# A change to a kernel

A Trainium2 kernel in raw Bass. Each change is traced through the code before it is run; then its result is given, and at the end why.

## The inputs

From the reference program:

~~~python
kernel_name = 'mk_gnn_resnorm_d2_gnn_r8_2baa54'
~~~

The reference program's inputs, by name, type and shape:

~~~text
x: float32 [12500, 128]
src: int32 [412500]
dst: int32 [412500]
edge_attr_4: float32 [412500, 4]
edge_attr_64: float32 [412500, 64]
node_vec1: float32 [12500, 1]
L0_gnn_W1: float32 [128, 128]
L0_gnn_b1: float32 [128]
L0_gnn_W2: float32 [128, 128]
L0_gnn_b2: float32 [128]
L1_gnn_W_sc0: float32 [32, 32]
L1_gnn_W_sc1: float32 [32, 32]
L1_gnn_W_l1_0: float32 [32, 32]
L1_gnn_W_l1_1: float32 [32, 32]
L1_gnn_W_fc1: float32 [64, 64]
L1_gnn_W_fc2: float32 [64, 128]
L1_gnn_W_l2_A0: float32 [32, 32]
L1_gnn_W_l2_B0: float32 [32, 32]
L1_gnn_W_l2_C1: float32 [32, 32]
L1_gnn_W_l2_D1: float32 [32, 32]
L1_gnn_W_l3_A: float32 [32, 1]
L1_gnn_W_l3_B: float32 [32, 1]
~~~

## The kernel

This version passes the check below. Parts that the changes do not touch are left out, as marked.

~~~python
from contextlib import ExitStack
import numpy as np
import concourse.bass as bass
from concourse import mybir
from concourse.alu_op_type import AluOpType as ALU
ACT = mybir.ActivationFunctionType
AX = mybir.AxisListType
F32 = mybir.dt.float32
BF16 = mybir.dt.bfloat16
I32 = mybir.dt.int32
I16 = mybir.dt.int16
F16 = mybir.dt.float16
U8 = mybir.dt.uint8
F32R = mybir.dt.float32r
P = 128
# ... lines 16 to 18 left out
MUL = 32
# ... lines 20 to 22 left out
T = 8
GE = P * T
NG = -(-E // GE)
SLOTS = 8
FAR = 1 << 14
TC = -(-NG // P)
QB = 4
WIDE = P // 2
LAST = (NB + 1) * P - WIDE
# ... lines 32 to 48 left out
UNIT = 4
UNITS_OF = P // UNIT
UBANKS = 2
URING = 3
# ... lines 53 to 58 left out
SPAN = 2 * BLK
# ... lines 60 to 64 left out
USLOTS = 3
# ... lines 66 to 94 left out
def staged_steps(engine, stages, slots=2):
# ... lines 96 to 116 left out
def later(g, n):
    return not isinstance(g, int) or g >= n
# ... lines 119 to 125 left out
        self.engine, self.c = engine, c
# ... lines 127 to 135 left out
class Constants:
    def __init__(self, nc, ctx, c, w):
        self.c, self.w, self.n_loads = c, w, 0
        def sb(name, shape, dt=F32):
            return ctx.enter_context(nc.sbuf_tensor(name, shape, dt))
# ... lines 141 to 159 left out
        self.cleared = sem("weights_cleared")
        self.made = sem("masks_made")
    def make_iotas(self, pool):
        pool.iota(self.iota_i[:], [[1, P]], base=0, channel_multiplier=0).then_inc(self.iotas, 1)
        pool.iota(self.col_i[:], [[1, 1]], base=0, channel_multiplier=1).then_inc(self.iotas, 1)
        pool.iota(self.vec_i[:], [[1, 3], [3, MUL]], base=MUL, channel_multiplier=-1).then_inc(self.iotas, 1)
        pool.iota(self.quad_i[:], [[-MUL, 4]], base=0, channel_multiplier=1).then_inc(self.iotas, 1)
    def load(self, sp):
# ... lines 168 to 187 left out
        sp.wait_ge(self.cleared, 1)
        load(self.l3[0:MUL, 0:1], w["L1_gnn_W_l3_A"])
        load(self.l3[0:MUL, 1:2], w["L1_gnn_W_l3_B"])
        for i in range(2):
            half = slice(ES * i, ES * (i + 1))
            load(c.w_fc1[half, half], w["L1_gnn_W_fc1"])
            for to, at in enumerate((0, 2, 1, 3)):
                load(c.w_fc2[half, P * i + MUL * to:P * i + MUL * (to + 1)],
                     w["L1_gnn_W_fc2"][:, MUL * at:MUL * (at + 1)])
    def make_masks(self, dve):
# ... lines 198 to 200 left out
        dve.memset(c.w_fc2[:], 0.0).then_inc(self.cleared, 1)
        dve.memset(c.one_row[:], 1.0)
        dve.wait_ge(self.iotas, 4)
        dve.tensor_copy(c.iota[:], self.iota_i[:]).then_inc(self.made, 1)
# ... lines 205 to 208 left out
        dve.tensor_scalar(c.ident[:], c.iota[:], self.col[:, 0:1], None, ALU.is_equal)
        dve.tensor_reduce(self.vec_mask[:], self.vec_hit[:], AX.X, ALU.add).then_inc(self.made, 1)
# ... lines 211 to 233 left out
class BoundsTable:
    def __init__(self, nc, ctx, c, dst_groups, bounds_dram, base_dram):
        self.nc = nc
        self.c, self.dst_groups, self.bounds_dram, self.base_dram = c, dst_groups, bounds_dram, base_dram
        def sb(name, shape, dt=F32):
            return ctx.enter_context(nc.sbuf_tensor(name, shape, dt))
# ... lines 240 to 247 left out
        self.base = sb("bt_base", [P, TC])
# ... lines 249 to 255 left out
    def store(self, sp):
        c = self.c
        sp.wait_ge(self.step, 6)
        with self.nc.allow_non_contiguous_dma(reason="a table of a few numbers per partition"):
            sp.dma_start(self.bounds_dram.rearrange("(c p) e -> p c e", p=P), self.bounds[:]).then_inc(self.moved, 16)
            sp.dma_start(self.base_dram.rearrange("(c p) -> p c", p=P), self.base[:]).then_inc(self.moved, 16)
        sp.wait_ge(self.moved, 32)
        sp.dma_start(c.bounds[:], self.bounds_dram.rearrange("(a g) e -> a (g e)", a=1)).then_inc(self.moved, 16)
        sp.dma_start(c.base[:], self.base_dram.partition_broadcast(P)).then_inc(self.moved, 16)
        sp.wait_ge(self.moved, 64)
    def work_out(self, dve):
# ... lines 267 to 277 left out
        dve.tensor_copy(self.base[:], self.least[:]).then_inc(self.step, 1)
        dve.wait_ge(self.step, 3)
        dve.tensor_scalar(self.bounds[:, :, 1], self.most_in[:], 1.0, None, ALU.add).then_inc(self.step, 1)
def find_rows(nc, c, w, coarse, fine, dst_groups, node_vec, bounds_dram, base_dram, row_i, own):
    ctx = ExitStack()
    with ctx:
# ... lines 284 to 289 left out
        def sb(n, shape, dt=F32):
            return ctx.enter_context(nc.sbuf_tensor("w_" + n, shape, dt))
# ... lines 292 to 311 left out
        with nc.Block() as block:
# ... lines 313 to 324 left out
            def _(pool):
                pool.iota(first_i[:], [[OWN, WP]], base=0, channel_multiplier=0).then_inc(iotas, 1)
                pool.iota(own_i[:], [[OWN * P, JG], [1, OWN]], base=0, channel_multiplier=OWN).then_inc(iotas, 1)
# ... lines 328 to 335 left out
            def _(dve):
# ... lines 337 to 356 left out
                for k in range(OWN):
                    last = dve.tensor_tensor(
                        near_lt[:, :, k, :], near_f[:],
                        own[:].rearrange("p (j k) -> p j k", k=OWN)[:, :, k:k + 1].to_broadcast([P, JG, FINE]),
# ... lines 361 to 363 left out
                dve.tensor_reduce(near[:], near_lt[:], AX.X, ALU.add).then_inc(made, 1)
                dve.wait_ge(made, 5)
                dve.tensor_tensor(row_i[:].rearrange("p (j k) -> p j k", k=OWN), near[:],
                                  quad_f[:, :, None].to_broadcast([P, JG, OWN]), ALU.add).then_inc(rows_ready, 1)
# ... lines 368 to 382 left out
def count_edges(nc, c, pairs_of_edges, row_i, own, degree_dram, a_dram):
    ctx = ExitStack()
    with ctx:
        def sb(n, shape, dt=F32):
            return ctx.enter_context(nc.sbuf_tensor("a_" + n, shape, dt))
# ... lines 388 to 413 left out
        sums = [ctx.enter_context(nc.psum_tensor(f"a_sums{i}", [P, UNIT, 256], F32)) for i in range(URING)]
        over_d = ctx.enter_context(nc.psum_tensor("a_over_d", [P, 512], F32))
        turned = ctx.enter_context(nc.psum_tensor("a_turned", [P, 2, 2 * P], F32))
# ... lines 417 to 423 left out
        LINKS = 2
        with nc.Block() as block:
            @block.gpsimd
            def _(pool):
                pool.iota(key_i[:], [[1, KEYS]], base=0, channel_multiplier=0).then_inc(iotas, 1)
                pool.iota(shift_i[:], [[1, 1]], base=-SLOT, channel_multiplier=1).then_inc(iotas, 1)
# ... lines 430 to 455 left out
            def _(dve):
                dve.memset(ones[:], 1.0)
                dve.tensor_copy(lo_tab[:], c.iota[:])
# ... lines 459 to 463 left out
                dve.tensor_scalar(shift[:], upper[:], float(HI), float(MISS), ALU.mult, ALU.add).then_inc(tables, 1)
                dve.wait_ge(tables, 3)
                def split_pair(m):
# ... lines 467 to 473 left out
                    dve.tensor_tensor(hit[:, b], of[:, :, :, 1],
                                      own[:, 2 * m:2 * m + 2, None].to_broadcast([P, 2, SLOT]), ALU.is_equal
                                      ).then_inc(taken, 1)
                    dve.wait_ge(chain, m * LINKS + 1)
                    dve.tensor_copy(lo[:, b], lo_i[:, b]).then_inc(chain, 1)
                    dve.wait_ge(taken, m + 1)
                    dve.scalar_tensor_tensor(key[:, b], hit[:, b], float(-MISS), hi_i[:, b], ALU.mult, ALU.add
                                             ).then_inc(split, 1)
                    dve.tensor_reduce(degree[:, 2 * m:2 * m + 2], hit[:, b], AX.X, ALU.add).then_inc(degree_ready, 1)
                def make_hot(n):
# ... lines 484 to 487 left out
                    for hot, tab, of, cols in ((lo_hot, lo_tab, lo_pair, P), (key_hot, key_tab, key_pair, KEYS)):
                        halves = [P, BATCH, cols // 2, 2]
                        last = dve.tensor_tensor(
                            hot[:, n % 2].rearrange("p s (l k) -> p s l k", k=2),
                            tab[:].rearrange("p (l k) -> p l k", k=2)[:, None].to_broadcast(halves),
                            of[:, m % 3, here, None, :].to_broadcast(halves), ALU.is_equal)
# ... lines 494 to 503 left out
                dve.tensor_reduce(total[:], degree[:], AX.X, ALU.add).then_inc(total_ready, 1)
                dve.wait_ge(all_ready, 1)
                dve.tensor_scalar(c.ok[:], turned[:, 0, 0:1], float(E), None, ALU.is_equal).then_inc(made, 1)
                dve.wait_ge(made, 1)
                dve.tensor_scalar(c.ok_far[:], c.ok[:], float(4 * FAR), None, ALU.mult)
                dve.tensor_scalar(slow[:], c.ok[:], float(1 - NG), float(NG), ALU.mult, ALU.add).then_inc(made, 1)
# ... lines 510 to 512 left out
                dve.tensor_reduce(c.out_degree[:], over_d[:, 0:HI * UNIT].rearrange("p (h d) -> p h d", d=UNIT),
                                  AX.X, ALU.add)
            @block.tensor
            def _(pe):
                def turn(m):
                    pe.wait_ge(chain, (m + 1) * LINKS)
# ... lines 519 to 521 left out
                    pe.transpose(turned[:, 0, 0:P], lo[:, m % 2].rearrange("p h e -> p (h e)"), c.ident[:])
                    pe.transpose(turned[:, 1, 0:P], key[:, m % 2].rearrange("p h e -> p (h e)"), c.ident[:]
# ... lines 524 to 535 left out
                for u in range(ALL):
# ... lines 537 to 541 left out
                    for i in range(UNIT):
                        n = u * UNIT + i
                        mm = pe.matmul(sums[u % URING][:, i, 0:KEYS], lo_hot[:, n // BATCH % 2, n % BATCH],
# ... lines 545 to 554 left out
                pe.matmul(turned[:, 0, 0:1], ones[:], total[:], start=True, stop=True).then_inc(all_ready, 1)
            @block.scalar
            def _(act):
                def keep(m):
# ... lines 559 to 561 left out
                    act.activation(lo_pair[:, m % 3], turned[:, 0, 0:P, None].to_broadcast([P, P, 2]), ACT.Copy)
                    act.activation(key_pair[:, m % 3], turned[:, 1, 0:P, None].to_broadcast([P, P, 2]), ACT.Identity,
# ... lines 564 to 567 left out
                for u in range(ALL):
# ... lines 569 to 573 left out
                    act.activation(
                        a_sb[:, m % 2].rearrange("p h (g d) -> p h g d", g=2)[:, :, :, at * UNIT:(at + 1) * UNIT],
                        sums[u % URING][:, :, 0:KEYS].rearrange("p d (g h) -> p h g d", g=2), ACT.Copy
# ... lines 577 to 579 left out
def norm_degrees(nc, c, edges, degree_dram):
    ctx = ExitStack()
    with ctx:
        def sb(n, shape, dt=F32):
            return ctx.enter_context(nc.sbuf_tensor("s_" + n, shape, dt))
        def sem(n):
            return ctx.enter_context(nc.semaphore("s_" + n))
# ... lines 587 to 599 left out
        turned = ctx.enter_context(nc.psum_tensor("s_turned", [P, 512], F32))
# ... lines 601 to 603 left out
        LINKS = 3
# ... lines 605 to 608 left out
        with nc.Block() as block:
# ... lines 610 to 620 left out
            def _(dve):
                dve.tensor_scalar(degree[:, 0], c.out_degree[:], c.ok[:, 0:1], None, ALU.mult)
                dve.wait_ge(turned_ready, 1)
                dve.tensor_scalar(degree[:, 1], turned[:, 0:NB], c.ok[:, 0:1], None, ALU.mult).then_inc(done, 1)
                dve.wait_ge(done, 1)
                dve.sem_inc(group_past, 1)
                with groups(dve, "dve") as g:
# ... lines 628 to 632 left out
                    dve.wait_ge(chain, dve.snap(g * LINKS + 1))
                    dve.tensor_scalar(hi[:].rearrange("p k t -> p (k t)"), hi_i[:], c.ok_far[:, 0:1], None, ALU.add
                                      ).then_inc(chain, 1)
                    dve.tensor_copy(lo[:].rearrange("p k t -> p (k t)"), lo_i[:])
                    dve.wait_ge(chain, dve.snap(g * LINKS + 2))
                    dve.tensor_tensor(hi[:], hi[:], far[:, None, :].to_broadcast([P, 2, T]), ALU.add).then_inc(chain, 1)
                    dve.wait_ge(chain, dve.snap(g * LINKS + 3))
                    for k in range(2):
                        dve.tensor_tensor(hot_lo[:, k], c.iota[:, None, 0:P].to_broadcast([P, T, P]),
                                          lo[:, k, :, None].to_broadcast([P, T, P]), ALU.is_equal)
                        last = dve.tensor_tensor(hot_hi[:, k], c.iota[:, None, 0:HI].to_broadcast([P, T, HI]),
                                                 hi[:, k, :, None].to_broadcast([P, T, HI]), ALU.is_equal)
                    last.then_inc(hot_ready, 1)
                    dve.wait_ge(counts_ready, dve.snap(g + 1))
                    dve.tensor_tensor(degree[:], degree[:], counts[:, :, 0:HI], ALU.add).then_inc(group_past, 1)
# ... lines 648 to 655 left out
            def _(pe):
                pe.wait_ge(landed, 16)
                pe.transpose(turned[:, 0:NB], rows[:], c.ident[0:NB, 0:NB]).then_inc(turned_ready, 1)
# ... lines 659 to 669 left out
def convolve_counts(nc, c, name, table, a_dram, acc, scaled=None):
    ctx = ExitStack()
    with ctx:
        def sb(n, shape, dt=F32):
            return ctx.enter_context(nc.sbuf_tensor(f"{name}_{n}", shape, dt))
        def sem(n):
            return ctx.enter_context(nc.semaphore(f"{name}_{n}"))
# ... lines 677 to 680 left out
        wide = [sb(f"wide_{n}", [P, USLOTS, 2, SPAN], F32R) for n in ("act", "dve")]
        sums = [ctx.enter_context(nc.psum_tensor(f"{name}_sums{i}", [P, SPAN], F32)) for i in range(2)]
# ... lines 683 to 685 left out
        cleared, ready, lead_ready, part0, part1, sums_kept = [
            sem(n) for n in ("cleared", "ready", "lead_ready", "part0", "part1", "sums_kept")]
# ... lines 688 to 702 left out
        def widen(n, unit):
# ... lines 704 to 707 left out
            return (wide[unit % 2][:, slot, 0:h].rearrange("p h (b d) -> p b h d", b=2)[:, 0:k],
                    raw[:, n % ASLOTS, 0:k, h0:h0 + h, :])
        with nc.Block() as block:
            @block.sync
            def _(sp):
                def load_x(i):
# ... lines 714 to 718 left out
                    if i == NHC - 1:
                        sp.wait_ge(cleared, 1)
# ... lines 721 to 740 left out
            def _(act):
                def take_lead(i):
                    slot = i % XSLOTS
                    if scaled is not None:
                        act.wait_ge(ready, i + 1)
                        for p, s, to in rows(scaled, i):
                            act.dma_start(to, x[p, slot, s]).then_inc(kept[slot], 16)
                    act.wait_ge(lead_ready, i + 1)
                    act.activation(parts[:, 0, i * HCH:(i + 1) * HCH], lead[:].bitcast(F32), ACT.Copy
                                   ).then_inc(part0, 1)
                def keep(s):
                    act.wait_ge(dve_used, 2 * (s + 1) * NHC)
                    g, past = 4 * s, 4 * s + 2 * blocks_of(s)
                    while g < past:
# ... lines 755 to 757 left out
                        mul = act.activation(by_own[:, j, k:k + some],
                                             sums[s % 2][:, at:at + some * P].rearrange("p (k q) -> p k q", q=P),
                                             ACT.Copy, scale=c.ok[:, 0:1])
                        g += some
                    mul.then_inc(sums_kept, 1)
                for n in range(NSPAN * NHC):
# ... lines 764 to 766 left out
                    for k in range(2):
# ... lines 768 to 770 left out
                        to, of = widen(n, 2 * k)
                        act.activation(to, of, ACT.Copy).then_inc(act_wide, 1)
# ... lines 773 to 776 left out
            def _(dve):
                dve.memset(flat[:, NB * P:(NB + 1) * P], 0.0)
                def scale(i):
                    slot = i % XSLOTS
                    if i == NHC - 1:
# ... lines 782 to 785 left out
                        dve.memset(x[:, slot, HCH - 1, :], 0.0).then_inc(cleared, 1)
                    dve.wait_ge(x_landed[slot], rows_of_slot(i))
                    if scaled is not None:
                        dve.tensor_tensor(x[:, slot], x[:, slot],
                                          c.dout[:, i * HCH:(i + 1) * HCH, None].to_broadcast([P, HCH, D]), ALU.mult
                                          ).then_inc(ready, 1)
                def take_lead(i):
                    if i == NHC - 1:
                        dve.wait_ge(cleared, 1)
# ... lines 795 to 805 left out
                scale(0)
                for n in range(NSPAN * NHC):
                    if n < NHC:
                        take_lead(n)
                        if n + 1 < NHC:
                            scale(n + 1)
                        take_rest(n)
                    dve.wait_ge(raw_landed[n % ASLOTS], n // ASLOTS * 16 + 16)
                    for k in range(2):
# ... lines 815 to 817 left out
                        to, of = widen(n, 2 * k + 1)
                        dve.tensor_copy(to, of).then_inc(dve_wide, 1)
            @block.tensor
            def _(pe):
                for s in range(NSPAN):
                    if s >= 2:
                        pe.wait_ge(sums_kept, s - 1)
                    for i in range(NHC):
# ... lines 826 to 830 left out
                        for unit, k in enumerate(UNITS):
                            due = 2 * n + unit // 2
                            pe.wait_ge((act_wide, dve_wide)[unit % 2], due + 1)
                            for j in range(k):
                                for part in range(2):
                                    cols = blocks_of(s) * BLK
                                    mm = pe.matmul(sums[s % 2][:, 0:cols], parts[:, part, h],
                                                   wide[unit % 2][:, due % USLOTS, j, 0:cols],
# ... lines 839 to 841 left out
def convolve_rest(nc, c, name, table, edges, acc):
    ctx = ExitStack()
    with ctx:
        def sb(n, shape, dt=F32):
            return ctx.enter_context(nc.sbuf_tensor(f"{name}_{n}", shape, dt))
        def sem(n):
            return ctx.enter_context(nc.semaphore(f"{name}_{n}"))
# ... lines 849 to 852 left out
        hot = sb("hot", [P, T, WIDE])
        flat = acc[:].rearrange("p b n -> p (b n)")
        sums = ctx.enter_context(nc.psum_tensor(f"{name}_sums", [P, 512], F32))
        ends_landed, rows_landed, rel_ready, hot_ready, sums_ready, sums_added, group_past = [
            sem(n) for n in ("ends_landed", "rows_landed", "rel_ready", "hot_ready", "sums_ready", "sums_added",
# ... lines 858 to 862 left out
        with nc.Block() as block:
# ... lines 864 to 869 left out
            def _(pool):
                landed_reg = pool.alloc_register(f"{name}_pool_landed")
                with groups(pool, "pool") as g:
# ... lines 873 to 875 left out
                    for t in range(T):
# ... lines 877 to 879 left out
                        ).then_inc(rows_landed, 16)
            @block.vector
            def _(dve):
# ... lines 883 to 888 left out
                with groups(dve, "dve") as g:
                    dve.wait_ge(ends_landed, dve.snap(g * 16 + 16))
                    dve.tensor_scalar(rel[:], ends[:, T:2 * T], c.base[:, bass.ds(g, 1)], c.ok_far[:, 0:1],
                                      ALU.subtract, ALU.add).then_inc(rel_ready, 1)
                    dve.reg_add(rels, rels, 1)
                    dve.load([first, past], c.bounds[0:1, bass.ds(g * 2, 2)])
                    with dve.Fori(first, past, WIDE) as at:
                        dve.wait_ge(rel_ready, rels)
                        dve.tensor_tensor(hot[:], c.iota[:, None, 0:WIDE].to_broadcast([P, T, WIDE]),
                                          rel[:, :, None].to_broadcast([P, T, WIDE]), ALU.is_equal
# ... lines 899 to 901 left out
                        dve.tensor_scalar(rel[:], rel[:], float(-WIDE), None, ALU.add).then_inc(rel_ready, 1)
                        dve.reg_add(rels, rels, 1)
                        dve.wait_ge(sums_ready, visits)
                        there = bass.ds(dve.snap(at, min_val=0, max_val=LAST), WIDE)
                        dve.tensor_tensor(flat[:, there], flat[:, there], sums[:, 0:WIDE], ALU.add
# ... lines 907 to 910 left out
            def _(pe):
# ... lines 912 to 914 left out
                with groups(pe, "pe") as g:
                    rows_due = pe.snap(g * (16 * T) + 16 * T)
                    pe.load([first, past], c.bounds[0:1, bass.ds(g * 2, 2)])
                    with pe.Fori(first, past, WIDE):
                        pe.wait_ge(rows_landed, rows_due)
                        pe.wait_ge(hot_ready, visits)
                        for t in range(T):
                            mm = pe.matmul(sums[:, 0:WIDE], rows[:, t, :], hot[:, t, :], start=t == 0, stop=t == T - 1)
                        mm.then_inc(sums_ready, 1)
                        pe.reg_add(visits, visits, 1)
def first_nodes(nc, c, acc, table):
    ctx = ExitStack()
    with ctx:
# ... lines 928 to 931 left out
        agg_ready, prod_ready, bias_ready, made = [
            ctx.enter_context(nc.semaphore("n1_" + n)) for n in ("agg_ready", "prod_ready", "bias_ready", "made")]
        stored = [ctx.enter_context(nc.semaphore(f"n1_stored{i}")) for i in range(2)]
        with nc.Block() as block:
            @block.gpsimd
            def _(pool):
                def body(i, b, blocks):
                    if later(i, 2):
                        pool.wait_ge(made, i - 1)
                    k = len(blocks)
                    pool.tensor_tensor(bias[:, b, 0:k], c.b1[:, None, :].to_broadcast([P, k, D]),
                                       c.dout[:, bass.ds(i * QB, k), None].to_broadcast([P, k, D]),
# ... lines 944 to 946 left out
            def _(act):
                def body(i, b, blocks):
                    if later(i, 2):
                        act.wait_ge(prod_ready, i - 1)
                    act.activation(agg[:, b, 0:len(blocks)], acc[:, bass.ds(i * QB, len(blocks)), :],
                                   ACT.Copy).then_inc(agg_ready, 1)
                node_steps(act, body)
            @block.tensor
            def _(pe):
                def body(i, b, blocks):
                    pe.wait_ge(agg_ready, i + 1)
                    if later(i, 2):
# ... lines 959 to 964 left out
            def _(dve):
                def body(i, b, blocks):
                    if later(i, 2):
# ... lines 968 to 970 left out
                    for j, n in enumerate(blocks):
                        last = dve.scalar_tensor_tensor(out[0:n, b, j], prod[b][0:n, j, :],
                                                        c.dinout[0:n, bass.ds(i * QB + j, 1)], bias[0:n, b, j],
                                                        ALU.mult, ALU.add)
# ... lines 975 to 988 left out
class Norm:
    def __init__(self, nc, ctx, name):
        sb = lambda n, shape: ctx.enter_context(nc.sbuf_tensor(name + n, shape, F32))
# ... lines 992 to 1015 left out
    def take_root(self, act, i, b, blocks):
        act.wait_ge(self.var_ready, i + 1)
        if later(i, 2):
# ... lines 1019 to 1030 left out
    def apply_scaled(self, act, y, out, i, b, blocks):
        act.wait_ge(self.shift_ready, i + 1)
        for j, n in enumerate(blocks):
            last = act.activation(out[0:n, j], y[0:n, j], ACT.Identity, bias=self.shift[0:n, b, j:j + 1],
                                  scale=self.rstd[0:n, b, j:j + 1])
# ... lines 1036 to 1042 left out
def second_nodes(nc, c, x, acc, x1_dram, table, skip_dram):
    ctx = ExitStack()
    with ctx:
        def sb(n, shape):
            return ctx.enter_context(nc.sbuf_tensor("n2_" + n, shape, F32))
        def sem(n):
            return ctx.enter_context(nc.semaphore("n2_" + n))
# ... lines 1050 to 1058 left out
        turned = ctx.enter_context(nc.psum_tensor("n2_turned", [P, QB, P], F32))
        both = [ctx.enter_context(nc.psum_tensor(f"n2_both{b}", [P, QB, 2 * D], F32)) for b in range(2)]
# ... lines 1061 to 1067 left out
        with nc.Block() as block:
            @block.sync
            def _(sp):
                def load(i, slot, blocks):
                    if later(i, AHEAD):
# ... lines 1073 to 1091 left out
            def _(act):
                act.wait_ge(s.set_up, 1)
                def stage_sums(i, b, blocks):
                    if later(i, 2):
                        act.wait_ge(prod_ready, i - 1)
                    act.activation(agg[:, b, 0:len(blocks)], acc[:, bass.ds(i * QB, len(blocks)), :], ACT.Copy
                                   ).then_inc(agg_ready, 1)
                def turn(i, b, blocks):
                    act.wait_ge(turned_ready, i + 1)
                    if later(i, 2):
                        act.wait_ge(both_ready, i - 1)
                    act.activation(x1t[:, b, 0:len(blocks)], turned[:, 0:len(blocks)], ACT.Copy
                                   ).then_inc(x1t_ready, 1)
                def scale_features(i, b, blocks):
                    act.wait_ge(both_ready, i + 1)
                    if later(i, 2):
                        act.wait_ge(feat_stored[b], (i - b) * 16)
                    for j, n in enumerate(blocks):
                        last = act.activation(feat[0:n, b, j], both[b][0:n, j, :], ACT.Copy,
                                              scale=c.node_vec[0:n, bass.ds(i * QB + j, 1)])
# ... lines 1112 to 1115 left out
            def _(pe):
                def convolve(i, b, blocks):
                    pe.wait_ge(agg_ready, i + 1)
                    if later(i, 2):
# ... lines 1120 to 1123 left out
                def turn(i, b, blocks):
                    pe.wait_ge(x1_ready, i + 1)
                    if later(i, 1):
                        pe.wait_ge(x1t_ready, i)
                    for j, n in enumerate(blocks):
                        mm = pe.transpose(turned[:, j, 0:n], x1[0:n, b, j], c.ident[0:n, 0:n])
                    mm.then_inc(turned_ready, 1)
                def features(i, b, blocks):
                    pe.wait_ge(x1t_ready, i + 1)
                    if later(i, 2):
# ... lines 1134 to 1140 left out
            def _(pool):
                def add_bias(i, slot, blocks):
# ... lines 1143 to 1147 left out
                    if later(i, 2):
                        pool.wait_ge(y_ready, i - 1)
                    if blocks[-1] == P:
                        last = pool.tensor_tensor(xb[:, b], xin[:, slot], c.b2[:, None, :].to_broadcast([P, QB, D]),
                                                  ALU.add)
                    else:
                        for j, n in enumerate(blocks):
                            last = pool.tensor_tensor(xb[0:n, b, j], xin[0:n, slot, j], c.b2[0:n], ALU.add)
                    last.then_inc(xb_ready, 1)
                staged_steps(pool, [add_bias], AHEAD)
            @block.vector
            def _(dve):
                dve.memset(turned[:], 0.0)
                s.clear(dve)
                def residual(i, b, blocks):
                    dve.wait_ge(xb_ready, i + 1)
                    dve.wait_ge(prod_ready, i + 1)
                    if later(i, 2):
                        dve.wait_ge(x1_ready, i - 1)
                    for j, n in enumerate(blocks):
                        last = dve.scalar_tensor_tensor(y[0:n, b, j], prod[b][0:n, j, :],
                                                        c.din[0:n, bass.ds(i * QB + j, 1)], xb[0:n, b, j],
                                                        ALU.mult, ALU.add)
                    last.then_inc(y_ready, 1)
                    dve.wait_ge(s.set_up, 1)
                    dve.wait_ge(y_ready, i + 1)
                    s.statistics(dve, y[:, b], i, b, blocks)
                def normalise(i, b, blocks):
                    s.invert_root(dve, i, b, blocks)
                    if later(i, 2):
                        dve.wait_ge(turned_ready, i - 1)
                        dve.wait_ge(x1_stored[b], (i - b) * 8)
                    s.apply(dve, y[:, b], x1[:, b], i, b, blocks).then_inc(x1_ready, 1)
                staged_steps(dve, [residual, normalise])
def product_edges(nc, c, table, edges, attr, scalars, acc):
    ctx = ExitStack()
    with ctx:
        def sb(n, shape, dt=F32):
            return ctx.enter_context(nc.sbuf_tensor("t_" + n, shape, dt))
        def ps(n, shape=(P, 512)):
            return ctx.enter_context(nc.psum_tensor("t_" + n, list(shape), F32))
        def sem(n):
            return ctx.enter_context(nc.semaphore("t_" + n))
        ends = sb("ends", [P, SLOTS, 2 * T], I32)
        attrs = sb("attrs", [P, SLOTS, T, 4])
        scal = sb("scal", [P, SLOTS, T * ES])
# ... lines 1194 to 1201 stand in the diff
        msg_bc = sb("msg_bc", [P, 2, T, D])
# ... lines 1203 to 1210 stand in the diff
        groups_past, cleared, rel_ready, hot_ready, sums_ready, sums_added = [
            sem(n) for n in ("groups_past", "cleared", "rel_ready", "hot_ready", "sums_ready", "sums_added")]
        turned_ready, scal_t_ready, layer1_ready, hidden_ready, weight_ready, msg_ready, chain_sem = [
            sem(n) for n in ("turned_ready", "scal_t_ready", "layer1_ready", "hidden_ready", "weight_ready",
                             "msg_ready", "chain")]
        ad_ready = sem("ad_ready")
        with nc.Block() as block:
            @block.sync
            def _(sp):
                past_reg, landed_reg = sp.alloc_register("t_sp_past"), sp.alloc_register("t_sp_landed")
                def body(g, slot, r):
                    at = g * GE if not isinstance(g, int) else min(g * GE, E - GE)
                    if later(g, SLOTS):
                        past = worked_out(sp, past_reg, g - (SLOTS - 1))
                        landed = worked_out(sp, landed_reg, r * (16 * T))
                        sp.wait_ge(turned_ready, past)
                    sp.dma_start(scal[:, slot], scalars[bass.ds(at, GE), :].rearrange("(p t) e -> p (t e)", t=T)
                                 ).then_inc(loaded[slot], 16)
                    if later(g, SLOTS):
                        sp.wait_ge(groups_past, past)
                        sp.wait_ge(rows_landed[slot], landed)
                    sp.dma_start(ends[:, slot, :], edges[bass.ds(g, 1)].rearrange("a p e -> p (a e)")
                                 ).then_inc(loaded[slot], 16)
                    if later(g, SLOTS):
                        sp.wait_ge(msg_ready, past)
                    sp.dma_start(attrs[:, slot].rearrange("p t k -> p (t k)"),
                                 attr[bass.ds(at, GE), :].rearrange("(p t) e -> p (t e)", t=T)
                                 ).then_inc(loaded[slot], 16)
                split_groups(sp, body)
            @block.gpsimd
            def _(pool):
                landed_reg, past_reg = pool.alloc_register("t_pool_landed"), pool.alloc_register("t_pool_past")
                def body(g, slot, r):
                    landed = worked_out(pool, landed_reg, r * 48 + 48)
                    past = worked_out(pool, past_reg, g - (SLOTS - 1))
                    pool.wait_ge(loaded[0], 48)
                    pool.wait_ge(loaded[slot], landed)
                    if later(g, SLOTS):
                        pool.wait_ge(msg_ready, past)
                    for t in range(T):
                        pool.indirect_dma_start(
                            out=rows[:, slot, t, :], out_offset=None, in_=table,
                            in_offset=bass.IndirectOffsetOnAxis(ap=ends[:, slot, t:t + 1], axis=0),
                        ).then_inc(rows_landed[slot], 16)
                split_groups(pool, body)
            @block.scalar
            def _(act):
                def turn(g):
                    act.wait_ge(turned_ready, g + 1)
                    if later(g, 1):
                        act.wait_ge(layer1_ready, g)
                    act.activation(scal_t[:], turned[:], ACT.Copy).then_inc(scal_t_ready, 1)
                def hide(g):
                    act.wait_ge(layer1_ready, g + 1)
                    if later(g, 1):
                        act.wait_ge(weight_ready, g)
                    act.activation(hidden[:], layer1[:], ACT.Silu, scale=0.125).then_inc(hidden_ready, 1)
                def scale_ad(g, slot, r):
                    act.wait_ge(loaded[slot], r * 48 + 48)
                    if later(g, 2):
# ... lines 1271 to 1278 stand in the diff
                turn(1)
                scale_ad(0, 0, 0)
                hide(1)
                def body(g, slot, r):
                    if not isinstance(g, int) or g + 2 < NG:
                        turn(g + 2)
                    if not isinstance(g, int) or g + 1 < NG:
                        scale_ad(g + 1, (slot + 1) % SLOTS, r + (slot + 1) // SLOTS)
                    if not isinstance(g, int) or g + 2 < NG:
                        hide(g + 2)
                split_groups(act, body)
            @block.tensor
            def _(pe):
                visits = pe.alloc_register("t_pe_visits")
                bounds = Bounds(pe, "t_pe_bound", c)
                bounds.load(0, 0)
                side = pe.alloc_register("t_pe_side")
                pe.reg_mov(visits, 1)
                pe.reg_mov(side, 0)
# ... lines 1298 to 1312 stand in the diff
                    if later(g, 2):
                        pe.wait_ge(msg_ready, g - 1)
                    for j in range(T // 2):
                        mm = pe.matmul(weight[b][:, 2 * j:2 * j + 2, :], hidden[:, j * P:(j + 1) * P],
                                       c.w_fc2[:], start=True, stop=True)
                    mm.then_inc(weight_ready, 1)
                turn(0, 0, 0)
                layer_1(0)
                turn(1, 1, 0)
                layer_2(0, 0)
                layer_1(1)
                def body(g, slot, r):
                    first, past = bounds.of(slot)
                    if not isinstance(g, int) or g + 2 < NG:
                        turn(g + 2, (slot + 2) % SLOTS, r + (slot + 2) // SLOTS)
                    if not isinstance(g, int) or g + 1 < NG:
                        layer_2(g + 1, (slot + 1) % 2)
                    bounds.load_next(g, slot)
                    if not isinstance(g, int) or g + 2 < NG:
                        layer_1(g + 2)
                    msg_due = pe.snap(g + 1)
                    with pe.Fori(first, past, WIDE):
                        of = pe.snap(side, min_val=0, max_val=1)
                        pe.wait_ge(msg_ready, msg_due)
                        pe.wait_ge(hot_ready, visits)
                        for t in range(T):
                            pe.matmul(sums[:, of, 0:WIDE], msg_ad[:, slot % 2, t, :], hot[:, of, t, :],
                                      start=t == 0, stop=t == T - 1)
                        for t in range(T):
                            mm = pe.matmul(sums[:, of, WIDE:2 * WIDE], msg_bc[:, slot % 2, t, :], hot[:, of, t, :],
                                           start=t == 0, stop=t == T - 1)
                        mm.then_inc(sums_ready, 1)
                        pe.reg_mod(side, visits, 2)
                        pe.reg_add(visits, visits, 1)
                split_groups(pe, body)
# ... lines 1348 to 1354 stand in the diff
                before = dve.alloc_register("t_dve_before")
                side = dve.alloc_register("t_dve_side")
                side_before = dve.alloc_register("t_dve_side_before")
                bounds = Bounds(dve, "t_dve_bound", c)
                bounds.load(0, 0)
                dve.reg_mov(visits, 0)
                dve.reg_mov(rels, 0)
# ... lines 1362 to 1368 stand in the diff
                    of = dve.snap(side_before, min_val=0, max_val=1)
                    dve.wait_ge(sums_ready, visits)
                    dve.wait_ge(sums_added, visits)
                    dve.tensor_tensor(flat[:, :, at], flat[:, :, at],
                                      sums[:, of, 0:2 * WIDE].rearrange("p (k d) -> p k d", k=2), ALU.add
                                      ).then_inc(sums_added, 1)
# ... lines 1375 to 1406 stand in the diff
                    first, past = bounds.of(slot)
                    messages(g, slot, r)
                    dve.wait_ge(loaded[slot], r * 48 + 48)
                    dve.wait_ge(rel_ready, rels)
                    dve.tensor_scalar(rel[:], ends[:, slot, T:2 * T], c.base[:, bass.ds(g, 1)], None,
                                      ALU.subtract).then_inc(rel_ready, 1)
                    dve.reg_add(rels, rels, 1)
# ... lines 1414 to 1420 stand in the diff
                        dve.reg_add(visits, visits, 1)
                        dve.reg_add(rels, rels, 1)
                        dve.reg_mov(before, at)
                        dve.reg_mov(side_before, side)
                        dve.reg_mod(side, visits, 2)
                        dve.wait_ge(hot_ready, visits)
                        dve.tensor_scalar(rel[:], rel[:], float(-WIDE), None, ALU.add).then_inc(rel_ready, 1)
                    dve.sem_inc(groups_past, 1)
                split_groups(dve, body)
                add_sums()
def last_nodes(nc, c, acc_ad, acc_bc, x1_dram, skip_dram, out_dram):
    ctx = ExitStack()
    with ctx:
        def sb(n, shape):
            return ctx.enter_context(nc.sbuf_tensor("n3_" + n, shape, F32))
        def sem(n):
            return ctx.enter_context(nc.semaphore("n3_" + n))
        W = D + 1
        agg = sb("agg", [P, 2, 2, QB, P])
        x1 = sb("x1", [P, AHEAD, QB, D])
        skip = sb("skip", [P, AHEAD, QB, D])
        turned_skip = sb("turned_skip", [P, QB, D])
        mix = sb("mix", [P, 2, QB, D])
        y = sb("y", [P, AHEAD, QB, D])
        out = sb("out", [P, 2, QB, D])
        raw, angle, turns, whole, r1, r2, r3, fold, cos_arg, sin_arg, cos, sin, sin_vec = [
            sb(n, [P, NB]) for n in ("raw", "angle", "turns", "whole", "r1", "r2", "r3", "fold", "cos_arg",
                                     "sin_arg", "cos", "sin", "sin_vec")]
        s = Norm(nc, ctx, "n3_")
        conv = [ctx.enter_context(nc.psum_tensor(f"n3_conv{b}", [P, 2, 512], F32)) for b in range(2)]
        agg_ready, conv_ready, conv_kept, angles, trig_ready, mix_ready, y_ready, out_ready, tail = [
            sem(n) for n in ("agg_ready", "conv_ready", "conv_kept", "angles", "trig_ready", "mix_ready",
                             "y_ready", "out_ready", "tail")]
        skip_turned = sem("skip_turned")
        s.semaphores(sem)
        landed = [sem(f"landed{i}") for i in range(AHEAD)]
        stored = [sem(f"stored{i}") for i in range(2)]
        with nc.Block() as block:
            @block.sync
            def _(sp):
                def load(i, slot, blocks):
                    if later(i, AHEAD):
# ... lines 1463 to 1475 left out
            def _(act):
                def stage_sums(i, b, blocks):
                    k = len(blocks)
                    if later(i, 2):
                        act.wait_ge(conv_ready, i - 1)
                    act.activation(agg[:, b, 0, 0:k], acc_ad[:, bass.ds(i * QB, k), :], ACT.Copy)
                    act.activation(agg[:, b, 1, 0:k], acc_bc[:, bass.ds(i * QB, k), :], ACT.Copy
# ... lines 1483 to 1488 left out
                def normalise(i, slot, blocks):
                    b = slot % 2
                    if later(i, 2):
# ... lines 1492 to 1495 left out
            def _(pool):
                pool.wait_ge(trig_ready, 2)
                def mixed(i, slot, blocks):
# ... lines 1499 to 1505 left out
                    if later(i, 1):
                        pool.wait_ge(mix_ready, i)
                    for p, sl in parts:
                        rows, k = p.stop, sl.stop - sl.start
                        last = pool.tensor_tensor(
                            turned_skip[p, sl], skip[p, slot, sl],
                            cos[p, bass.ds(i * QB + sl.start, k), None].to_broadcast([rows, k, D]), ALU.mult)
                    last.then_inc(skip_turned, 1)
                    pool.wait_ge(skip_turned, i + 1)
                    if later(i, 2):
                        pool.wait_ge(y_ready, i - 1)
                    for p, sl in parts:
                        last = pool.tensor_tensor(mix[p, b, sl], turned_skip[p, sl], x1[p, slot, sl], ALU.add)
# ... lines 1519 to 1521 left out
            def _(pe):
                def body(i, b, blocks):
                    pe.wait_ge(agg_ready, i + 1)
                    if later(i, 2):
                        pe.wait_ge(conv_kept, i - 1)
                    for j, n in enumerate(blocks):
                        to = conv[b][0:n, j // 2, (j % 2) * W:(j % 2 + 1) * W]
                        pe.matmul(to, agg[:, b, 0, j, 0:n], c.w_ad[:], start=True, stop=False)
                        mm = pe.matmul(to, agg[:, b, 1, j, 0:n], c.w_bc[:], start=False, stop=True)
# ... lines 1531 to 1533 left out
            def _(dve):
# ... lines 1535 to 1551 left out
                link(2, dve.tensor_scalar(turns[:], angle[:], 1.0 / (2 * PI), ROUND, ALU.mult, ALU.add))
                link(3, dve.tensor_scalar(whole[:], turns[:], -ROUND, None, ALU.add))
                link(4, dve.scalar_tensor_tensor(r1[:], whole[:], -TAU_A, angle[:], ALU.mult, ALU.add))
                link(5, dve.scalar_tensor_tensor(r2[:], whole[:], -TAU_B, r1[:], ALU.mult, ALU.add))
                link(6, dve.scalar_tensor_tensor(r3[:], whole[:], -TAU_C, r2[:], ALU.mult, ALU.add))
                link(7, dve.scalar_tensor_tensor(fold[:], r3[:], -1.0, r3[:], ALU.mult, ALU.max))
                link(8, dve.tensor_scalar(cos_arg[:], fold[:], -1.0, PI / 2, ALU.mult, ALU.add))
# ... lines 1559 to 1561 left out
                def residual(i, slot, blocks):
                    b = slot % 2
                    dve.wait_ge(mix_ready, i + 1)
                    if later(i, AHEAD):
                        dve.wait_ge(out_ready, i - (AHEAD - 1))
                    for j, n in enumerate(blocks):
                        at = bass.ds(i * QB + j, 1)
                        last = dve.scalar_tensor_tensor(y[0:n, slot, j], acc_ad[0:n, at, :].rearrange("p a d -> p (a d)"),
                                                        sin_vec[0:n, at], mix[0:n, b, j], ALU.mult, ALU.add)
# ... lines 1571 to 1574 left out
                def normalise(i, slot, blocks):
                    if later(i, 2):
# ... lines 1577 to 1579 left out
def gnn_kernel(nc, x, edges, pairs_of_edges, coarse, fine, dst_groups, attr, scalars, node_vec, w, out):
# ... lines 1581 to 1592 left out
    with ctx:
        def sb(name, shape, dt=F32):
            return ctx.enter_context(nc.sbuf_tensor(name, shape, dt))
# ... lines 1596 to 1600 left out
        c.iota = sb("c_iota", [P, P])
# ... lines 1602 to 1610 left out
        c.base = sb("c_base", [P, TC * P])
# ... lines 1612 to 1670 left out
~~~

## The check

Each version is built for the chip and then run in the instruction-level simulator with its race detector on. The run must end, and the outputs must be finite and agree with the reference within bounds. A version can fail by a data race, a semaphore race, a deadlock, NaN or inf, wrong values, a read of memory that it has not written, or a refusal by the build. The simulator fills memory that was never written with NaN and refuses most reads of bytes that still belong to an earlier tile.

## Change 1, to the kernel above

~~~diff
--- before.py
+++ after.py
@@ -1194,8 +1194,7 @@
         rows = sb("rows", [P, SLOTS, T, D])
         scal_t = sb("scal_t", [P, T // 2 * P])
         hidden = sb("hidden", [P, T // 2 * P])
-        ad = sb("ad", [P, 2, T, 2 * MUL])
-        g0e = sb("g0e", [P, T, 3, MUL])
+        cg = sb("cg", [P, T, MUL])
         ge = sb("ge", [P, T, 3, MUL])
         dot = sb("dot", [P, T, MUL])
         msg_ad = sb("msg_ad", [P, 2, T, D])
@@ -1203,8 +1202,10 @@
         rel = sb("rel", [P, T])
         hot = sb("hot", [P, 2, T, WIDE])
         sums = ps("sums", (P, 2, 512))
-        turned = ps("turned")
-        layer1 = ps("layer1")
+        layer1 = turned = ps("turned")
+        edge = ps("edge")
+        e1 = edge[:, 0:3 * T].rearrange("p (t k) -> p t k", k=3)
+        columns = edge[:, P:P + WIDE]
         weight = [ps(f"weight{i}", (P, T, 4 * MUL)) for i in range(2)]
         loaded = [sem(f"loaded{i}") for i in range(SLOTS)]
         rows_landed = [sem(f"rows_landed{i}") for i in range(SLOTS)]
@@ -1271,8 +1272,8 @@
                         act.wait_ge(msg_ready, g - 1)
                     act.wait_ge(weight_ready, g + 1)
                     for t in range(T):
-                        mul = act.activation(ad[:, slot % 2, t], weight[slot % 2][:, t, 0:2 * MUL], ACT.Copy,
-                                             scale=attrs[:, slot, t, 0:1])
+                        ad = weight[slot % 2][:, t, 0:2 * MUL]
+                        mul = act.activation(ad, ad, ACT.Copy, scale=attrs[:, slot, t, 0:1])
                     mul.then_inc(ad_ready, 1)
                 turn(0)
                 hide(0)
@@ -1298,15 +1299,13 @@
                 def turn(g, slot, r):
                     pe.wait_ge(loaded[slot], r * 48 + 48)
                     if later(g, 1):
-                        pe.wait_ge(scal_t_ready, g)
+                        pe.wait_ge(hidden_ready, g)
                     for j in range(T // 2):
                         mm = pe.transpose(turned[:, j * P:(j + 1) * P], scal[:, slot, j * P:(j + 1) * P],
                                           c.ident[:])
                     mm.then_inc(turned_ready, 1)
                 def layer_1(g):
                     pe.wait_ge(scal_t_ready, g + 1)
-                    if later(g, 1):
-                        pe.wait_ge(hidden_ready, g)
                     pe.matmul(layer1[:], c.w_fc1[:], scal_t[:], start=True, stop=True).then_inc(layer1_ready, 1)
                 def layer_2(g, b):
                     pe.wait_ge(hidden_ready, g + 1)
@@ -1348,7 +1347,8 @@
             @block.vector
             def _(dve):
                 dve.memset(acc[:], 0.0)
-                dve.memset(sums[:], 0.0).then_inc(cleared, 1)
+                dve.memset(sums[:], 0.0)
+                dve.tensor_copy(columns, c.iota[:, 0:WIDE]).then_inc(cleared, 1)
                 dve.wait_ge(cleared, 1)
                 visits = dve.alloc_register("t_dve_visits")
                 rels = dve.alloc_register("t_dve_rels")
@@ -1362,7 +1362,7 @@
                 dve.reg_mov(before, LAST)
                 dve.reg_mov(side, 0)
                 dve.reg_mov(side_before, 1)
-                LINKS = 4
+                LINKS = 5
                 flat = acc[:].rearrange("p k b n -> p k (b n)")
                 def add_sums():
                     at = bass.ds(dve.snap(before, min_val=0, max_val=LAST), WIDE)
@@ -1375,32 +1375,33 @@
                 def messages(g, slot, r):
                     b = slot % 2
                     w = weight[b]
-                    e0 = attrs[:, slot, :, 0:1]
-                    e1 = attrs[:, slot, :, 1:4]
+                    ad = w[:, :, 0:2 * MUL]
                     g0 = rows[:, slot, :, 0:MUL]
                     g1 = rows[:, slot, :, MUL:D].rearrange("p t (k u) -> p t k u", k=3)
                     base = g * LINKS
                     wide = [P, T, 3, MUL]
                     dve.wait_ge(loaded[slot], r * 48 + 48)
-                    dve.wait_ge(rows_landed[slot], r * (16 * T) + 16 * T)
                     if later(g, 1):
                         dve.wait_ge(msg_ready, g)
+                    dve.tensor_copy(e1, attrs[:, slot, :, 1:4]).then_inc(chain_sem, 1)
+                    dve.wait_ge(rows_landed[slot], r * (16 * T) + 16 * T)
+                    dve.wait_ge(ad_ready, g + 1)
+                    dve.wait_ge(chain_sem, base + 1)
                     dve.tensor_tensor(ge[:], g1, e1[:, :, :, None].to_broadcast(wide), ALU.mult
                                       ).then_inc(chain_sem, 1)
-                    dve.tensor_tensor(g0e[:], g0[:, :, None, :].to_broadcast(wide),
-                                      e1[:, :, :, None].to_broadcast(wide), ALU.mult).then_inc(chain_sem, 1)
-                    dve.wait_ge(ad_ready, g + 1)
+                    dve.tensor_tensor(cg[:], w[:, :, 2 * MUL:3 * MUL], g0, ALU.mult).then_inc(chain_sem, 1)
                     dve.tensor_tensor(msg_ad[:, b, :, MUL:D].rearrange("p t (k u) -> p t k u", k=3),
-                                      ad[:, b, :, None, MUL:2 * MUL].to_broadcast(wide), g1, ALU.mult)
-                    dve.tensor_tensor(msg_ad[:, b, :, 0:MUL], ad[:, b, :, 0:MUL], g0, ALU.mult
+                                      ad[:, :, None, MUL:2 * MUL].to_broadcast(wide), g1, ALU.mult)
+                    dve.tensor_tensor(msg_ad[:, b, :, 0:MUL], ad[:, :, 0:MUL], g0, ALU.mult
                                       ).then_inc(chain_sem, 1)
                     bounds.load_next(g, slot)
-                    dve.wait_ge(chain_sem, base + 3)
+                    dve.wait_ge(chain_sem, base + 4)
                     dve.tensor_reduce(dot[:], ge[:].rearrange("p t k u -> p t u k"), AX.X, ALU.add
                                       ).then_inc(chain_sem, 1)
                     dve.tensor_tensor(msg_bc[:, b, :, MUL:D].rearrange("p t (k u) -> p t k u", k=3),
-                                      w[:, :, None, 2 * MUL:3 * MUL].to_broadcast(wide), g0e[:], ALU.mult)
-                    dve.wait_ge(chain_sem, base + 4)
+                                      cg[:, :, None, :].to_broadcast(wide),
+                                      e1[:, :, :, None].to_broadcast(wide), ALU.mult)
+                    dve.wait_ge(chain_sem, base + 5)
                     dve.tensor_tensor(msg_bc[:, b, :, 0:MUL], w[:, :, 3 * MUL:4 * MUL], dot[:], ALU.mult
                                       ).then_inc(msg_ready, 1)
                 def body(g, slot, r):
@@ -1414,7 +1415,7 @@
                     with dve.Fori(first, past, WIDE) as at:
                         to = dve.snap(side, min_val=0, max_val=1)
                         dve.wait_ge(rel_ready, rels)
-                        dve.tensor_tensor(hot[:, to], c.iota[:, None, 0:WIDE].to_broadcast([P, T, WIDE]),
+                        dve.tensor_tensor(hot[:, to], columns[:, None, :].to_broadcast([P, T, WIDE]),
                                           rel[:, :, None].to_broadcast([P, T, WIDE]), ALU.is_equal
                                           ).then_inc(hot_ready, 1)
                         add_sums()
~~~

### Trace

1. The diff, hunk by hunk.
 - Buffers: `ad` [P,2,T,64] and `g0e` go; `cg` [P,T,32] comes.
 - PSUM: `layer1 = turned = ps("turned")`; new `edge`, viewed as `e1` (columns 0..23) and `columns` (128..191).
 - ACT `scale_ad`: scales `weight[slot % 2][:, t, 0:64]` in place.
 - PE `turn`: waits on `hidden_ready` g instead of `scal_t_ready` g. `layer_1` loses its `hidden_ready` wait.
 - DVE set-up: `cleared` moves from the `sums` memset to a copy of `c.iota` into `columns`.
 - `LINKS` 4 → 5.
 - `messages`: copies `e1` to PSUM, waits on `ad_ready` earlier, forms `cg` from weights and `g0`, and multiplies `cg` by `e1`.
 - `hot` compares `columns` with `rel`.

2. PSUM space. `sums` [P,2,512] takes 2 banks, `turned` 1, `edge` 1, and each `weight` is 8*128*4 = 4096 B, so 2 banks, 4 in all. The total is 8 of 8 banks, as before (`layer1` gave its bank to `edge`). SBUF: `ad` was 4096 B and `g0e` 3072 B per partition; `cg` is 1024 B. Space shrinks.

3. Does the shared bank of `turned` and `layer1` lose data? For group 0: PE transposes four 128-column blocks, filling all 512 columns, `turned_ready` = 1. ACT `turn(0)` copies to `scal_t`, `scal_t_ready` = 1. PE `layer_1(0)` waits for `scal_t_ready` 1, so the ACT read has completed before the matmul overwrites the bank. `hide(0)` waits on `layer1_ready` 1, reads, and makes `hidden_ready` 1. PE `turn(1)` waits on `pe.wait_ge(hidden_ready, g)` with g = 1, so the Silu read has ended. The removed wait in `layer_1(1)` (`hidden_ready` 1) is therefore already met by `turn(1)` earlier on the PE queue. The removed `scal_t_ready` g in `turn(g)` is implied too, since `hidden_ready` g follows `layer_1(g-1)`, which waited for it. Accesses by PE and ACT to this bank strictly alternate. Each write is a `start=True` matmul or a transpose, so no old bits accumulate.

4. Can the tighter wait make a cycle? Prologue, PE: `turn(0)`, `layer_1(0)`, `turn(1)`, `layer_2(0)`, `layer_1(1)`. ACT: `turn(0)`, `hide(0)`, `turn(1)`, `scale_ad(0)`, `hide(1)`. `turn(1)` on PE needs `hide(0)`, second on ACT, whose only need is `layer1_ready` 1. `scale_ad(0)` needs `weight_ready` 1 from `layer_2(0)`, which needs `hidden_ready` 1. `hide(1)` needs `layer1_ready` 2 and `weight_ready` 1.
 Body 0: PE `turn(2)` needs `hidden_ready` 2, from `hide(1)`; then `layer_2(1)`, and `layer_1(2)` needs `scal_t_ready` 3 from ACT's `turn(2)`, first in its body. No cycle.
 A middle body g: PE `turn(g+2)` needs `hide(g+1)`, in ACT body g-1 behind `scale_ad(g)`. That needs `weight_ready` g+1, from `layer_2(g)` in PE body g-1, and `msg_ready` g-1, from DVE `messages(g-2)`. All lie earlier. At the end, PE `turn`/`layer_1` and ACT `turn`/`hide` share the guard `g + 2 < NG`, so counts agree.

5. Does the earlier `ad_ready` wait in DVE block anything? `messages(g)` needs `scale_ad(g)`, which needs `msg_ready` g-1 and weights for g. Neither depends on `messages(g)` itself. The visits of g-1 on PE come before PE body g, and the DVE's later `sums_ready` waits concern visits already offered through `hot_ready`. It unblocks.

6. In-place weights. ACT reads and writes columns 0..63 of each 128-column block after `weight_ready` g+1. DVE reads any column of that tensor only after `dve.wait_ge(ad_ready, g + 1)`, now placed ahead of `cg` as well. So could ACT and DVE meet in one bank, which the Trainium skill's PSUM page says collides even at disjoint columns? While DVE works on `weight[g%2]`, ACT may be on `scale_ad(g+1)`, the other tensor and other banks. `scale_ad(g+2)` waits for `msg_ready` g+1, incremented by the last DVE read of group g. PE `layer_2(g+2)` has the same bound. No meeting remains. Input and output share one access pattern element by element, fp32, and ScalarE may read and write PSUM.

7. `edge` bank. Writers: DVE's `tensor_copy(columns, ...)` and `tensor_copy(e1, ...)`. Readers: DVE only. No second engine touches it. `columns` is read after `dve.wait_ge(cleared, 1)`, with `cleared` on the copy itself. `e1` is read after `chain_sem` base + 1. Its overwrite in the next group follows `dve.wait_ge(msg_ready, g)`, and the last reader (`msg_bc[..., MUL:D]`) precedes that increment on the DVE queue.

8. The `sums` memset lost its own increment. Its first DVE reader is `add_sums` with `side_before` = 1, and PE's first write waits on `hot_ready` 1. Both sit behind `cleared`, raised by the copy queued after the memset. The Trainium skill calls the VectorE queue strict FIFO, with the next op not starting until the pipe empties except when not held. Does the copy finishing prove the memset finished? On one in-order pipe the later, separate output stream ends last; in addition, `messages(0)` puts many DVE ops and waits between the memset and either use.

9. `chain_sem` counts. Per group: e1 copy 1, `ge` 2, `cg` 3, second `msg_ad` 4, `dot` 5, matching `LINKS = 5`. Group 0 waits 1, 4, 5; group 1 has base 5 and waits 6, 9, 10. All increments come from DVE in order, so no other increment can stand in. `dot` reads `ge` at base + 4 and the product reads `cg` after the same wait; the last product waits for `dot` at base + 5. `ge`, `cg` and `dot` are overwritten after `msg_ready` g.

10. Operand legality. The Trainium skill says a second PSUM tensor input on VectorE is read as zeros. Input pairs: `ge` = SBUF `g1` × PSUM `e1`; `cg` = PSUM `w` × SBUF `g0`; `msg_ad` = PSUM `ad` × SBUF rows; `msg_bc` = SBUF `cg` × PSUM `e1`; last = PSUM `w` × SBUF `dot`; `hot` = PSUM `columns` × SBUF `rel`. One PSUM input each. Keeping `cg` in SBUF is what saves the `msg_bc` pair. All are fp32 at 4-byte offsets.

11. Values and shapes. `e1` is [P,8,3], broadcast to [P,8,3,32]; `cg[:, :, None, :]` fits the same. (w·g0)·e1 replaces w·(g0·e1), a rounding change only. `columns` equals `c.iota[:, 0:64]`. The name `e1` resolves to the outer view since the local assignment is removed; `e0` and `g0e` have no remaining user in the printed lines.

12. Attribute slot reuse: the DVE copy waits `loaded[slot]` at r*48+48, and SP reloads `attrs` only after `msg_ready` g-7, which covers both ACT's scale and the DVE copy.

13. Weighing: no fault was found. The riskiest access is the shared `turned`/`layer1` bank, closed by `pe.wait_ge(hidden_ready, g)` in `turn`; next comes in-place scaling, closed by the moved `ad_ready` wait. The forecast is a pass.

Verdict before the run: it passes the check (chance of passing: 90 in 100).

### Result

The version passed the check. It also gave the right result on a Trainium2 chip.

## Why change 1 passed

A near version failed with a data race:

~~~text
PsumBankConflict: PSUM bank conflict (core 0): Activation WRITE(t_sums) and the earlier DVE WRITE(t_sums) both use PSUM bank 0, partitions 0-31, and nothing orders them: the earlier instruction is DVE instruction #3197 and engine Activation is only synchronized with DVE instructions through #3196.
[cut]
~~~

From that version to this one (the hunks that bear on the fault; 5 others are left out):

~~~diff
--- before.py
+++ after.py
@@ -1203,8 +1203,8 @@
         hot = sb("hot", [P, 2, T, WIDE])
         sums = ps("sums", (P, 2, 512))
-        OF_E1, OF_IOTA = 2 * WIDE, 2 * WIDE + 3 * T
-        columns = sums[:, 0, OF_IOTA:OF_IOTA + WIDE]
-        turned = ps("turned")
-        layer1 = ps("layer1")
+        layer1 = turned = ps("turned")
+        edge = ps("edge")
+        e1 = edge[:, 0:3 * T].rearrange("p (t k) -> p t k", k=3)
+        columns = edge[:, P:P + WIDE]
         weight = [ps(f"weight{i}", (P, T, 4 * MUL)) for i in range(2)]
         loaded = [sem(f"loaded{i}") for i in range(SLOTS)]
@@ -1272,11 +1272,8 @@
                         act.wait_ge(msg_ready, g - 1)
                     act.wait_ge(weight_ready, g + 1)
-                    act.activation(sums[:, slot % 2, OF_E1:OF_E1 + 3 * T].rearrange("p (t k) -> p t k", k=3),
-                                   attrs[:, slot, :, 1:4], ACT.Copy)
                     for t in range(T):
-                        w = weight[slot % 2][:, t, 0:2 * MUL]
-                        mul = act.activation(w, w, ACT.Copy, scale=attrs[:, slot, t, 0:1])
+                        ad = weight[slot % 2][:, t, 0:2 * MUL]
+                        mul = act.activation(ad, ad, ACT.Copy, scale=attrs[:, slot, t, 0:1])
                     mul.then_inc(ad_ready, 1)
-                act.wait_ge(cleared, 1)
                 turn(0)
                 hide(0)
@@ -1353,8 +1348,7 @@
             def _(dve):
                 dve.memset(acc[:], 0.0)
-                dve.memset(sums[:], 0.0).then_inc(cleared, 1)
+                dve.memset(sums[:], 0.0)
+                dve.tensor_copy(columns, c.iota[:, 0:WIDE]).then_inc(cleared, 1)
                 dve.wait_ge(cleared, 1)
-                dve.tensor_scalar(columns, c.iota[:, 0:WIDE], 0.0, None, ALU.add).then_inc(cleared, 1)
-                dve.wait_ge(cleared, 2)
                 visits = dve.alloc_register("t_dve_visits")
                 rels = dve.alloc_register("t_dve_rels")
@@ -1382,7 +1376,5 @@
                     b = slot % 2
                     w = weight[b]
-                    e0 = attrs[:, slot, :, 0:1]
                     ad = w[:, :, 0:2 * MUL]
-                    e1 = sums[:, b, OF_E1:OF_E1 + 3 * T].rearrange("p (t k) -> p t k", k=3)
                     g0 = rows[:, slot, :, 0:MUL]
                     g1 = rows[:, slot, :, MUL:D].rearrange("p t (k u) -> p t k u", k=3)
@@ -1390,8 +1382,10 @@
                     wide = [P, T, 3, MUL]
                     dve.wait_ge(loaded[slot], r * 48 + 48)
-                    dve.wait_ge(rows_landed[slot], r * (16 * T) + 16 * T)
                     if later(g, 1):
                         dve.wait_ge(msg_ready, g)
+                    dve.tensor_copy(e1, attrs[:, slot, :, 1:4]).then_inc(chain_sem, 1)
+                    dve.wait_ge(rows_landed[slot], r * (16 * T) + 16 * T)
                     dve.wait_ge(ad_ready, g + 1)
+                    dve.wait_ge(chain_sem, base + 1)
                     dve.tensor_tensor(ge[:], g1, e1[:, :, :, None].to_broadcast(wide), ALU.mult
                                       ).then_inc(chain_sem, 1)
~~~

The likeliest place to break was the new PSUM home for `e1` and `columns`. Here both are views of `edge = ps("edge")`. DVE alone writes that bank, through `dve.tensor_copy(columns, c.iota[:, 0:WIDE])` and `dve.tensor_copy(e1, attrs[:, slot, :, 1:4])`, and DVE alone reads it. ACT no longer touches `t_sums`.

The near version put both views inside `sums`. There DVE wrote `columns` in `sums[:, 0, ...]` with the second increment of `cleared`, while ACT waited only on `act.wait_ge(cleared, 1)`, which the memset meets. ACT's `e1` copy for slot 0 then wrote bank 0. The message gives an Activation WRITE(t_sums) against DVE instruction #3197, with ACT synchronized only through #3196. The printed DVE writes to `sums` are the memset, which that wait covers, and `columns`, so #3197 is the `columns` write. The views occupied disjoint columns, yet the Trainium skill's PSUM page makes any two engines on one bank and quadrant at the same time a collision, and the message applies that by bank and partitions.

The shared `layer1 = turned` bank holds because PE's `pe.wait_ge(hidden_ready, g)` in `turn` follows the Silu read, and `layer_1` waits on `scal_t_ready`. The in-place scaling holds because DVE waits on `ad_ready` before any weight read.

The trace in hindsight. The forecast was right. Step 7 decided the point the near version failed on: `edge` is written and read by DVE alone. Steps 3, 4 and 6 close the shared bank and the in-place weights. Recounted: 2 + 1 + 1 + 4 = 8 PSUM banks; five `chain_sem` increments per group, with waits at base + 1, 4 and 5. Step 8's claim that the copy's end proves the memset's end was argued by inference; the check's pass supports the order in the simulator. Step 13 named the `turned` bank as riskiest, whereas the near run failed over the placement of `e1` and `columns`.

To carry over. When small tables move into spare columns of a PSUM bank, list every engine that touches the whole bank, and check that each cross-engine wait counts the last access there, reads included, not just the first clear.
